# Two attention stages, then a capacity-limited mixture of experts

A Trainium2 kernel in Tile, and a series of changes to it. Each change is traced through the code, then its result is given.

Phase A walks 64 tiles of 128 tokens and computes attention among the features of each head. In eight steps `c` per tile, TensorE forms scores in PSUM `pair` tiles, ScalarE takes their exponentials, and `sums` contracts them with `V` and moves the results through `Ss` into `nd`. For the columns `own`, VectorE, GpSimd and ScalarE work out part of the attention token by token into the `part` tiles, and `invert` adds these to `nd`. The tables `head`, `fill_a` and `fill_b` place such jobs, for tiles from two before the current one to the next, between the matmuls. The framework derives the waits from tile accesses, with a few manual dependencies beside them, and phases B and C then compute the second attention with the expert choice and the experts themselves.

## The inputs

The reference program's inputs, by name, type and shape:

~~~text
L0_attn_x: float32 [8, 1024, 256]
L0_attn_Wq: float32 [256, 1024]
L0_attn_bq: float32 [1024]
L0_attn_Wk: float32 [256, 1024]
L0_attn_bk: float32 [1024]
L0_attn_Wv: float32 [256, 1024]
L0_attn_bv: float32 [1024]
L0_attn_Wo: float32 [1024, 256]
L0_attn_bo: float32 [256]
L0_ffn_in_proj_w: float32 [768, 256]
L0_ffn_in_proj_b: float32 [768]
L0_ffn_out_proj_w: float32 [256, 256]
L0_ffn_out_proj_b: float32 [256]
L0_ffn_ln1_g: float32 [256]
L0_ffn_ln1_b: float32 [256]
L0_ffn_ln2_g: float32 [256]
L0_ffn_ln2_b: float32 [256]
L0_ffn_wg: float32 [256, 8]
L0_ffn_w1: float32 [8, 256, 1024]
L0_ffn_b1: float32 [8, 1024]
L0_ffn_w2: float32 [8, 1024, 256]
L0_ffn_b2: float32 [8, 256]
~~~

## The kernel

This version passes the check below. Parts that the changes do not touch are left out, as marked.

~~~python
from contextlib import ExitStack
import concourse.bass as bass
import concourse.tile as tile
from concourse import mybir
from concourse.masks import make_identity, make_upper_triangular
from concourse._compat import with_exitstack
FP = mybir.dt.float32
BF = mybir.dt.bfloat16
I32 = mybir.dt.int32
ET = mybir.EngineType
AF = mybir.ActivationFunctionType
ALU = mybir.AluOpType
AX = mybir.AxisListType
PSUM = bass.MemoryType.PSUM
P = 128
D = 256
DC = D // P
H1, C1 = 16, 64
HID = H1 * C1
L, N = 8, 1024
NT = L * N // P
NJ = N // P
E, FF = 8, 1024
FC = FF // P
CAP = L * N // E
PB = P // L
HW2 = 64
RW = 2 * D + 1
EARLY = 2
EPS = 1e-5
MASKED = 1e30
@with_exitstack
def fused_kernel(ctx: ExitStack, tc: tile.TileContext, a: dict, out: bass.AP):
    nc = tc.nc
    const = ctx.enter_context(tc.tile_pool(name="const", bufs=1))
    small = ctx.enter_context(tc.tile_pool(name="small", bufs=4))
    ident = const.tile([P, P], FP, name="ident")
    make_identity(nc, ident)
    mhalf = const.tile([P, 1], FP, name="mhalf")
    nc.gpsimd.memset(mhalf, -0.5)
    dram = ctx.enter_context(tc.tile_pool(name="dram", bufs=1, space=bass.MemoryType.DRAM))
    x1_d = dram.tile([L * N, D], FP, name="x1_d")
    lg_d = dram.tile([NJ, P, L, E], FP, name="lg_d")
    rows_d = dram.tile([L * N, RW], FP, name="rows_d")
    def norm_scalars(r, rs=None):
        st = small.tile([P, 6], FP, name="st")
        nc.vector.bn_stats(out=st, in_=r)
        mv = small.tile([P, 2], FP, name="mv")
        nc.vector.bn_aggr(out=mv, in_=st)
        ve = small.tile([P, 1], FP, name="ve")
        nc.gpsimd.tensor_scalar(ve, mv[:, 1:2], EPS, None, ALU.add)
        if rs is None:
            rs = small.tile([P, 1], FP, name="rs")
        nc.gpsimd.tensor_tensor(rs, ve, mhalf, ALU.pow)
        return mv[:, 0:1], rs
    both = ctx.enter_context(tc.tile_pool(name="both", bufs=1))
    share = {
        "wk": both.tile([P, DC, HID], FP, name="wk"),
        "wq": both.tile([P, DC, HID], FP, name="wq"),
        "wv": both.tile([P, DC, HID], FP, name="wv"),
        "bias": both.tile([P, 2, HID + 4 * E], FP, name="bias"),
        "V": both.tile([P, 2, H1, 4, 32], FP, name="V0"),
        "R": both.tile([P, 4, 8, C1], FP, name="R0"),
        "bqk": both.tile([P, 4], FP, name="bqk"),
        "in_b_v": both.tile([P, D + E], FP, name="row_in_b_v"),
        "wg": both.tile([P, DC, E], FP, name="wg"),
        "ww": both.tile([P, DC, 3, E], FP, name="ww"),
        "wrow": both.tile([P, 2, E], FP, name="wrow"),
        "mean": both.tile([P, E], FP, name="mean"),
        **{n: both.tile([P, DC], FP, name=f"col_{n}") for n in ("ln1_g", "ln1_b", "out_b")},
        "rep": both.tile([P, L, PB], BF, name="rep"),
        "other": both.tile([P, L, PB], BF, name="other"),
# ... lines 73 to 83 left out
    def matrix(t, axes):
        return t.rearrange(f"p {axes} -> p ({axes})")[:, : FC * D * (2 if axes == "j h u c" else 1)].rearrange("p (f d) -> p f d", d=D)
    V = matrix(share["V"], "j h u c")
# ... lines 87 to 92 left out
    late = ctx.enter_context(tc.tile_pool(name="late", bufs=1))
    keep = {
        "w12": late.tile([P, DC, E, D], FP, name="w12"),
        "acc": late.tile([P, E, D], FP, name="acc"),
        "hot": late.tile([P, E, NT], FP, name="hot"),
        "gain": late.tile([P, D], FP, name="gain"),
        "red": late.tile([P, NT], FP, name="red"),
# ... lines 100 to 104 left out
def constants(nc, late, keep):
    def new(name, shape):
        keep[name] = late.tile(shape, FP, name=name)
        return keep[name]
    def count(name, shape, pattern, base, step):
        nc.gpsimd.iota(
            new(name, shape), pattern=pattern, base=base, channel_multiplier=step, allow_small_or_imprecise_dtypes=True
        )
# ... lines 113 to 124 left out
def phase_a(tc, a, ident, x1_d, norm_scalars, share, view):
    nc = tc.nc
    G = 4
    NR = 4
# ... lines 129 to 152 left out
    with (
        tc.tile_pool(name="aw", bufs=1) as wp,
        tc.tile_pool(name="ax", bufs=2) as xp,
        tc.tile_pool(name="aone", bufs=1) as op,
        tc.tile_pool(name="atok", bufs=2) as tp,
        tc.tile_pool(name="apair", bufs=3, space=PSUM) as pq,
        tc.tile_pool(name="aps", bufs=1, space=PSUM) as pps,
        tc.manual_schedule(),
    ):
# ... lines 162 to 164 left out
        def load(t):
            xT = xp.tile([P, DC, P], FP, name="xT")
            nc.sync.dma_start(xT, xT_d[:, :, t * P : (t + 1) * P])
            xT_of[t] = xT
# ... lines 169 to 178 left out
        bv = wp.tile([P, HID // P], FP, name="bv")
# ... lines 180 to 182 left out
        wo = wp.tile([P, HID // P, D], FP, name="wo")
        nc.sync.dma_start(wo, a["Wo"].rearrange("(c p) d -> p c d", p=P))
        bo = wp.tile([P, D], FP, name="bo")
        nc.scalar.dma_start(bo, a["bo"].partition_broadcast(P))
        spare = [[wp.tile([P, 2, 512], FP, name=f"e{i}{j}") for j in range(2)] for i in range(3)]
        sel = wp.tile([P, 4, 32], BF, name="sel")
        late = wp.tile([P, 32], BF, name="late")
# ... lines 190 to 198 left out
        HH = HID // 2
        lim = {}
        for n, big in (("hi", 3e38), ("lo", -3e38)):
            lim[n] = wp.tile([P, HH], BF, name=f"lim_{n}")
            nc.vector.memset(lim[n], big)
            nc.vector.memset(lim[n].rearrange("p (h c) -> p h c", c=C1)[:, :, 0:1], -big)
        odd = wp.tile([P, 1], FP, name="odd")
        nc.vector.tensor_reduce(odd, ident.rearrange("p (t s) -> p s t", s=2)[:, 1, :], AX.X, ALU.add)
        minus = wp.tile([P, 4], FP, name="minus")
# ... lines 208 to 211 left out
        NV = 2 * H1 - TC // C1
        Rs, Ls, Vs = [], [], []
        for i in range(2):
            Ls.append(wp.tile([P, 16, 4, 32], FP, name=f"L{i}"))
            R = wp.tile([P, 4, 8, C1], FP, name=f"R{i}") if i else share["R"]
            nc.gpsimd.memset(R, 0.0)
            Rs.append(R)
            V = wp.tile([P, NV, 4, 32], FP, name=f"V{i}") if i else share["V"].rearrange("p j h u c -> p (j h) u c")[:, :NV]
# ... lines 220 to 223 left out
        def preset(i):
            nc.vector.tensor_copy(Ls[i], minus[:, None, :, None].to_broadcast([P, 16, 4, 32]))
        preset(0)
        event = wp.tile([1, 1], FP, name="event")
        wait = mybir.DependencyInfo(mybir.DependencyClass.Sync, mybir.DependencyReason.DATA)
        nd = wp.tile([P, 2, HID], FP, name="nd")
        Ss = [wp.tile([P, 4, 2 * G, C1], FP, name=f"S{i}") for i in range(2)]
        nc.gpsimd.memset(Ss[0][:, :, 2 * G - 2 :, 0:32], 0.0)
        nc.gpsimd.memset(Ss[1][:, :, :3, 0:32], 0.0)
        part = {w: wp.tile([P, 2, TC // 2], FP, name=f"part{w}") for w in (16, 8, 4, 2, 1)}
# ... lines 234 to 236 left out
        def proj_k(t, half):
            if half == 0:
                state["k", t] = xp.tile([P, HID], FP, name="k")
            k = state["k", t]
            cols = slice(half * 512, half * 512 + 512)
            ps = pps.tile([P, 512], FP, name="ps")
            for c in range(DC):
                nc.tensor.matmul(ps, xT_of[t][:, c, :], w["k"][:, c, cols], start=c == 0, stop=c == DC - 1)
            nc.vector.tensor_tensor(k[:, cols], ps, bias["k"][:, cols], ALU.add)
        def proj_v(t, half):
            if half == 0:
                state["vT", t] = op.tile([P, HID // P, P], FP, name="vT")
            vT = state["vT", t]
            ps = pps.tile([P, 512], FP, name="ps")
# ... lines 251 to 266 left out
        def spread_v(t, ww, half):
            src = state["vT", t].rearrange("p i (w u a b) -> p i w u a b", w=2, u=4, a=4)
            for qd in (2 * half, 2 * half + 1):
                r, at, n = qd // 2, H1 * (qd % 2), 8 - qd % 2 * (2 + qd // 2)
                V = Vs[ww][:, at + r : at + r + 2 * n - 1 : 2].rearrange("p i u (a b) -> p i u a b", a=4)
                for aa in range(4):
                    nc.vector.tensor_copy(
                        V[32 * aa : 32 * aa + 32, :, :, aa, 0:4],
                        src[32 * qd : 32 * qd + 32, :n, ww, :, aa, :],
                    )
        def proj_q(t, half):
            qm = state["qm", t]
            cols = slice(half * 512, half * 512 + 512)
            ps = pps.tile([P, 512], FP, name="ps")
            for c in range(DC):
                nc.tensor.matmul(ps, xT_of[t][:, c, :], w["q"][:, c, cols], start=c == 0, stop=c == DC - 1)
            nc.vector.scalar_tensor_tensor(
                qm[:, 0, cols], ps, C1**-0.5, bias["q"][:, cols], ALU.mult, ALU.add
            )
        def extrema(t, half):
            if half == 0:
                state["qm", t] = xp.tile([P, 2, HID], FP, name="qm")
            k = state["k", t]
            cols = slice(half * HH, half * HH + HH)
            hi = state["qm", t][:, 1, cols]
            nc.vector.tensor_tensor_scan(hi, lim["hi"], k[:, cols], 0.0, ALU.min, ALU.max)
            lo = op.tile([P, HH], FP, name="lo")
            state["scan", t, half] = nc.vector.tensor_tensor_scan(lo, lim["lo"], k[:, cols], 0.0, ALU.max, ALU.min)
            state["lo", t, half] = lo
        def products(t, half):
            qm = state["qm", t]
            cols = slice(half * HH, half * HH + HH)
            hi, lo = qm[:, 1, cols], state["lo", t, half]
            nc.gpsimd.tensor_tensor(hi, hi, qm[:, 0, cols], ALU.mult)
            nc.gpsimd.tensor_tensor(lo, lo, qm[:, 0, cols], ALU.mult)
        def maxima(t, half):
            hi, lo = state["qm", t][:, 1, half * HH : half * HH + HH], state["lo", t, half]
            nc.vector.tensor_tensor(hi, hi, lo, ALU.max)
        def build(t, r):
# ... lines 306 to 308 left out
            R = Rs[r % 2].rearrange("(x b s) c h i -> x b s c (h i)", b=4, s=2)
            q = state["qm", t][tok].rearrange("(x b) s f -> x b s f", b=4)
            moved = []
            for b in range(4):
                for s in range(2):
                    moved.append((None, nc.gpsimd.dma_start(R[:, b, s, b, :], q[:, b, s, cols])))
            Lt = Ls[r % 2].rearrange("(u a b s) g c j -> u a b s g c j", u=4, a=4, b=4)
            k = state["k", t][tok].rearrange("(u a b) (g j) -> u a b g j", u=4, a=4, j=32)
            for u in range(4):
                for aa in range(4):
                    queue = nc.scalar if t + r == 0 and aa % 2 else nc.sync
                    one = queue.dma_start(
                        Lt[u, aa, :, 0, :, aa, :], k[u, aa, :, 16 * g : 16 * g + 16, :]
# ... lines 322 to 324 left out
        def gather(r):
            one = nc.gpsimd.memset(event, 0.0)
            for _, dma in state["moved"]:
                tc.add_manual_dep(one.ins, dma.ins.name, wait, reason="operands")
            state["ready", r % 2] = one, state["moved"]
        def scores(t, c, which):
            r = c // 2
            R, Lt = Rs[r % 2], Ls[r % 2]
            h0 = (c % 2) * G
            pair = [pq.tile([P, 2, 512], FP, name="pair") for _ in range(2)]
            bank = [pair[u // 2][:, u % 2, :] for u in range(4)]
            work = plan[c % 4][which]
            n = max(w[2] for w in work)
            starts, at = {}, 0
            for h, jb, m, mask in work:
                starts[h] = at
                at += 4 * m
            fill = [starts[w[0]] for w in work if w[3]]
            masked = [w[0] for w in work if w[3]]
            a0, a1 = fill[0], fill[-1] + 4 * n
            for h, jb, m, mask in sorted(work, key=lambda w: w[3]):
                if h == masked[0]:
                    for u in range(4):
                        pr = slice(32 * u, 32 * u + 32)
                        nc.tensor.matmul(
                            bank[u][:, a0:a1].rearrange("p (n i) -> p n i", i=n)[:, :, 0:32],
# ... lines 351 to 356 left out
                for u in range(4):
                    pr = slice(32 * u, 32 * u + 32)
                    one = nc.tensor.matmul(
                        bank[u][:, starts[h] : starts[h] + 4 * m].rearrange("p (b i) -> p b i", i=m),
                        Lt[pr, 2 * (h0 + h) + jb].rearrange("p a j -> p (a j)"),
                        R[pr, :, h0 + h, 64 - m :],
                        start=not mask,
                        stop=not mask or h == masked[-1],
# ... lines 365 to 367 left out
                    tc.add_manual_dep(one.ins, ready.ins.name, wait, reason="operands")
# ... lines 369 to 372 left out
            for i in range(2):
                nc.scalar.activation(es[i][:, :, :at], pair[i][:, :, :at], AF.Exp)
            state["e", t, c, which] = es, starts
        def sums(t, c, which):
            ww, g = divmod(c, 4)
            h0 = g * G
            ps = pps.tile([P, 512], FP, name="sum")
            alone = which == "inner"
            heads = inner[g] if alone else (2 * which, 2 * which + 1)
            groups = (2,) if alone else (which, 2)
            spans, at = [], 0
            for h in heads:
                hp = h0 + h
                v = 2 * slot[hp // 2] + hp % 2
                todo = [(k, w) for k in groups for w in plan[g][k] if w[0] == h]
                width = max(w[2] for _, w in todo)
                dst = ps[:, at : at + 4 * width].rearrange("p (b i) -> p b i", b=4)
                spans.append((at, width))
                at += 4 * width
                for x, (k, (_, jb, n, _)) in enumerate(todo):
                    e, starts = state["e", t, c, k]
                    for u in range(4):
                        nc.tensor.matmul(
                            dst[32 * u : 32 * u + 32, :, width - n :],
                            Vs[ww][:, H1 * jb + v, u, :],
                            e[u // 2][:, u % 2, starts[h] : starts[h] + 4 * n].rearrange("p (b i) -> p b i", b=4),
                            start=x == 0,
                            stop=x == len(todo) - 1,
                            skip_group_check=True,
                        )
            last = alone or which == 1 and g not in inner
            if not alone:
                spare.append(state.pop(("e", t, c, which))[0])
            if last:
                spare.append(state.pop(("e", t, c, 2))[0])
            S = Ss[g // 2]
            to = G * (g % 2) + heads[0]
            pieces = [(0, 2)] if spans[0][1] == spans[1][1] else [(0, 1), (1, 1)]
            for x, nh in pieces:
                start, width = spans[x]
                nc.scalar.copy(
                    S[:, :, to + x : to + x + nh, C1 - width :].rearrange("p b h i -> p h b i"),
                    ps[:, start : start + 4 * nh * width].rearrange("p (h b i) -> p h b i", h=nh, b=4),
                )
            if alone and c == 6 and t + 1 < NT:
                token_v_more(t + 1, ps, 2 * P)
            if last and g % 2 == 1:
                tok = nd[64 * ww : 64 * ww + 64].rearrange("(x b) s f -> x b s f", b=4)
                Sx = S.rearrange("(x b) c h i -> x b c (h i)", b=8)
                for b in range(4):
                    for s in range(2):
                        nc.gpsimd.dma_start(
                            tok[:, b, s, (h0 - G) * C1 : (h0 + G) * C1], Sx[:, 4 if s else b, b, :]
                        )
        def token_v(t, ps):
            for i in range(2):
                nc.tensor.transpose(ps[:, (2 + i) * P : (3 + i) * P], state["vT", t][:, HID // P - 2 + i, :], ident)
            state["vt", t] = op.tile([P, TC], FP, name="vt")
            state["pv", t] = ps
        def token_v_more(t, ps, at):
            for x, (ch, r) in enumerate(((2, slice(96, 128)), (5, slice(0, 32)))):
                nc.tensor.matmul(
                    ps[:, at + 32 * x : at + 32 * x + 32],
                    state["vT", t][:, slot[ch], :],
                    ident[:, r],
                    start=True,
                    stop=True,
                )
            for x in range(2):
                nc.scalar.copy(
                    state["vt", t][:, (TC - 32) * x : (TC - 32) * x + 32], ps[:, at + 32 * x : at + 32 * x + 32]
                )
        def token_v_out(t):
            nc.scalar.copy(state["vt", t][:, 32 : TC - 32], state["pv", t][:, 2 * P :])
        def token_row(row, level, second):
            w, b, nb = level
            if w:
                return row.rearrange("p (b z i) -> p b z i", z=2, i=w)[:, b : b + nb, second, :]
            return row
        def token_tiles(t, n):
            tiles = []
            flat, at = None, 0
            for w, b, nb in levels[n]:
                if w > 1:
                    if flat is None:
                        size = sum(x * x * y for x, _, y in levels[n] if x > 1)
                        flat = (tp if n != "F" else op).tile([P, size], FP, name="s" if n != "F" else "s4")
                    s = flat[:, at : at + nb * w * w].rearrange("p (b i j) -> p b i j", b=nb, i=w)
                    at += nb * w * w
                else:
                    s = part[w][:, 1, :]
                    s = s[:, :, None] if w else s
                tiles.append(s)
            state["s", t, n] = flat, tiles
        def token_scores(t, n):
            token_tiles(t, n)
            for level, s in zip(levels[n], state["s", t, n][1]):
                w = level[0]
                k, q = token_row(state["k", t][:, own], level, 0), token_row(state["qm", t][:, 0, own], level, 1)
                if w > 1:
                    shape = [P, level[2], w, w]
                    k, q = k[:, :, None, :].to_broadcast(shape), q[:, :, :, None].to_broadcast(shape)
                nc.vector.tensor_tensor(s, k, q, ALU.mult)
        def token_less(t, n):
            for level, s in zip(levels[n], state["s", t, n][1]):
                w = level[0]
                m = token_row(state["qm", t][:, 1, own], level, 1)
                if w > 1:
                    m = m[:, :, :, None].to_broadcast([P, level[2], w, w])
                one = nc.gpsimd.tensor_tensor(s, s, m, ALU.subtract)
                if n == "A" and t + 1 < NT:
                    tc.add_manual_dep(one.ins, state["scan", t + 1, 0].ins.name, wait, reason="behind the scans")
        def token_exp(t, n):
            flat, tiles = state["s", t, n]
            nc.scalar.activation(flat, flat, AF.Exp)
            for level, s in zip(levels[n], tiles):
                if level[0] < 2:
                    nc.scalar.activation(s, s, AF.Exp)
        def token_weigh(t, n):
            for level, s in zip(levels[n], state["s", t, n][1]):
                w, b, nb = level
                v = token_row(state["vt", t], level, 0)
                if w < 2:
                    num = part[w][:, 0, :]
                    nc.vector.tensor_tensor(num[:, :, None] if w else num, s, v, ALU.mult)
                    continue
                nc.vector.tensor_reduce(token_place(level, 1), s, AX.X, ALU.add)
                nc.vector.tensor_tensor(s, s, v[:, :, None, :].to_broadcast([P, nb, w, w]), ALU.mult)
        def token_place(level, z):
            w, b, nb = level
            return part[w][:, z, :].rearrange("p (b i) -> p b i", i=w)[:, b : b + nb, :]
        def token_sums(t, n):
            for level, s in zip(levels[n], state["s", t, n][1]):
                if level[0] > 1:
                    nc.vector.tensor_reduce(token_place(level, 0), s, AX.X, ALU.add)
        columns = (slice(0, T0), own, slice(T0 + TC, HID))
        def invert(t, n):
            if n == 0:
                state["att", t] = op.tile([P, HID], FP, name="att")
            att = state["att", t]
            cols = columns[n]
            if n == 1:
                both = nd[:, :, own]
                nc.vector.tensor_tensor(both, both, corner, ALU.add)
                for w, p in part.items():
# ... lines 518 to 520 left out
                    nc.vector.tensor_tensor(rows, rows, p.rearrange("p s (b i) -> p s b i", i=w), ALU.add)
            nc.vector.reciprocal(att[:, cols], nd[:, 1, cols])
        def divide(t, n):
            att, cols = state["att", t], columns[n]
            nc.vector.tensor_tensor(att[:, cols], att[:, cols], nd[:, 0, cols], ALU.mult)
        def store(t):
            nc.sync.dma_start(x1_d[t * P : (t + 1) * P, :], state["x1o", t])
        def turn(t):
            state["attT", t] = op.tile([P, HID // P, P], FP, name="attT")
            ps = pq.tile([P, 2, 512], FP, name="pair").rearrange("p a (c t) -> p (a c) t", t=P)
            for c in range(HID // P):
                nc.tensor.transpose(ps[:, c, :], state["att", t][:, c * P : (c + 1) * P], ident)
            nc.scalar.copy(state["attT", t], ps)
        def residual(t):
            xr = op.tile([P, D], FP, name="xr")
            nc.sync.dma_start(xr, x_d[:, t, :])
            state["xr", t] = xr
        def residual_bias(t):
            xr = state["xr", t]
            nc.gpsimd.tensor_tensor(xr, xr, bo, ALU.add)
        def output_v(t):
            ps = pps.tile([P, 512], FP, name="ps")
            if t + 1 < NT:
                token_v(t + 1, ps)
            if 0 < t <= NT:
                state["po", t - 1] = ps
                output(t - 1, 0)
        def output_o(t):
            if t > 0:
                output(t - 1, 1)
            if t + 1 < NT:
                token_v_out(t + 1)
        def output(t, half):
            attT, ps = state["attT", t], state["po", t]
            for c in range(4 * half, 4 * half + 4):
                nc.tensor.matmul(
                    ps[:, :D], attT[:, c, :], wo[:, c, :], start=c == 0, stop=c == HID // P - 1
                )
            if half == 1:
                r = op.tile([P, D], FP, name="r")
                nc.vector.tensor_tensor(r, ps[:, :D], state["xr", t], ALU.add)
                state["r", t] = r, norm_scalars(r)
        def normal(t):
            r, (mean, rs) = state["r", t]
            o = op.tile([P, D], FP, name="x1o")
            nc.vector.tensor_scalar(o, r, mean, rs, ALU.subtract, ALU.mult)
            state["x1o", t] = o
# ... lines 568 to 581 left out
        def lead_mask():
            rep, other = share["rep"], share["other"]
            nc.vector.memset(rep, 0.0)
            nc.vector.memset(other, 0.0)
            for h in range(2):
                r = slice(h * HW2, h * HW2 + PB)
                nc.vector.tensor_copy(rep[r], ident[r, None, r].to_broadcast([PB, L, PB]))
                nc.vector.tensor_scalar(other[r], rep[r], -1.0, MASKED, ALU.add, ALU.mult)
            bqk = share["bqk"]
            nc.vector.tensor_scalar(bqk[:, 0:2], bqk[:, 0:2], HW2**-0.5, None, ALU.mult)
        def lead_logits():
            def column(n):
                return share[n][:, :, None].to_broadcast([P, DC, E])
            ww, wg, mean, wrow = (share[n] for n in ("ww", "wg", "mean", "wrow"))
            ones = share["wk"][:, 0, HID - P :]
            nc.vector.memset(ones, 1.0)
            w = ww[:, :, 0, :]
            nc.vector.tensor_tensor(w, wg, column("ln1_g"), ALU.mult)
            ps = pq.tile([P, 2, 512], FP, name="pair")
# ... lines 601 to 604 left out
            nc.vector.tensor_copy(view["wi"][:, :, 3 * D :], w)
            nc.vector.tensor_tensor(ww[:, :, 1, :], w, column("out_b"), ALU.mult)
            nc.vector.tensor_tensor(ww[:, :, 2, :], wg, column("ln1_b"), ALU.mult)
            for c in range(DC):
                nc.tensor.matmul(
                    ps[:, 1, : 2 * E],
                    ones,
                    ww[:, c, 1:, :].rearrange("p k e -> p (k e)"),
                    start=c == 0,
                    stop=c == DC - 1,
# ... lines 615 to 617 left out
        def lead_turn(k):
            ps = pq.tile([P, 2, 512], FP, name="pair")
            for i in range(4):
                for c in range(DC):
                    n = 2 * (i % 2) + c
                    nc.tensor.transpose(
                        ps[:, i // 2, n * P : (n + 1) * P], view["x"][0][:, 4 * k + i, c * P : (c + 1) * P], ident
                    )
            for i in range(4):
                (nc.scalar.copy if i % 2 else nc.vector.tensor_copy)(
                    view["xT"][:, :, :, 4 * k + i, :],
                    ps[:, i // 2, (i % 2) * D : (i % 2 + 1) * D].rearrange("p (c b n) -> p c b n", c=DC, n=PB),
                )
        def lead_qk(c, which):
            xT = view["xT"].rearrange("p c b l n -> p c (b l n)")
            ch = which * DC + c
            ps = pq.tile([P, 2, 512], FP, name="pair")
            for half in range(2):
                for d in range(DC):
                    nc.tensor.matmul(
                        ps[:, half, :],
                        view["wi"][:, d, ch * P : (ch + 1) * P],
                        xT[:, d, half * 512 : half * 512 + 512],
                        start=d == 0,
                        stop=d == DC - 1,
                    )
            nc.scalar.activation(
                view["qk"][:, c, which, :],
                ps.rearrange("p h n -> p (h n)"),
                AF.Identity,
                bias=share["bqk"][:, ch : ch + 1],
                scale=1.0 if which else HW2**-0.5,
            )
        def lead_v(k):
            xT = view["xT"].rearrange("p c b l n -> p c b (l n)")
            ps = pq.tile([P, 2, 512], FP, name="pair")
# ... lines 654 to 689 left out
        head = {
            1: [("", token_less, "A"), ("", token_less, "B")],
            5: [("", token_less, "C")],
        }
        fill_a = {
            0: [("", spread_v, 1, 0), ("", spread_v, 1, 1)],
            2: [("-", residual)],
            3: [("", token_less, "F"), ("+", products, 0)],
            4: [("+", maxima, 0)],
            5: [("+", products, 1), ("-", residual_bias)],
            6: [("--", normal), ("+", maxima, 1)],
            7: [("", token_sums, "C")],
        }
# ... lines 703 to 708 left out
        fill_b = {
            0: [("+", extrema, 0)],
            1: [("-", invert, 2), ("-", token_sums, "F"), ("-", invert, 1), ("-", divide, 1)],
            2: [("", token_scores, "F"), ("", token_weigh, "A"), ("", token_weigh, "B")],
            3: [("", token_sums, "A"), ("", token_sums, "B"), ("", token_scores, "C"), ("-", divide, 2)],
            4: [("-", turn), ("+", extrema, 1)],
            5: [("", token_weigh, "F"), ("+", spread_v, 0, 0), ("+", spread_v, 0, 1)],
            6: [("", token_weigh, "C")],
            7: [("+", token_scores, "A"), ("", invert, 0), ("+", token_scores, "B"), ("", divide, 0)],
        }
        def side(t, job):
            if job is None:
                return
            which, fn, *args = job
            tt = t + {"+": 1, "": 0, "-": -1, "--": -2, "all": 0}[which]
            if 0 <= tt < NT or which == "all":
                fn(tt, *args)
        proj_k(0, 0)
        extrema(0, 0)
        proj_q(0, 0)
        products(0, 0)
        maxima(0, 0)
        build(0, 0)
        gather(0)
# ... lines 733 to 735 left out
        proj_v(0, 1)
        spread_v(0, 0, 0)
        spread_v(0, 0, 1)
        token_v(0, pps.tile([P, 512], FP, name="ps"))
        token_v_more(0, state["pv", 0], 0)
        token_v_out(0)
        preset(1)
        extrema(0, 1)
        products(0, 1)
        maxima(0, 1)
        token_scores(0, "A")
        token_scores(0, "B")
        before = None
        for t in range(NT + 1):
            live, more = t < NT, t + 1 < NT
            for c in range(8):
                mixed = c % 4 in inner
                first = inner[c % 4][0] == 0 if mixed else 0
                for job in head.get(c, ()):
                    side(t, job)
                if live:
                    scores(t, c, 2)
                if c % 2 == 1 and (live and c < 7 or more):
                    gather((c + 1) // 2 % 4)
                if live and c % 2 == 0 and c < 6:
                    build(t, c // 2 + 1)
                elif c == 6 and more:
                    build(t + 1, 0)
                if before is not None:
                    sums(*before)
                    before = None
                if c == 6 and t + 2 < NT:
                    load(t + 2)
                if c == 7 and t > 1:
                    store(t - 2)
                for job in fill_a.get(c, ()):
# ... lines 772 to 779 left out
                if live:
                    if c % 4 > 1:
                        sums(t, c - 1, "inner")
                    if not mixed:
                        scores(t, c, 1)
                        sums(t, c, 0)
                    before = (t, c, int(first) if mixed else 1)
                for job in fill_b.get(c, ()):
                    side(t, job)
# ... lines 789 to 792 left out
def phase_b(tc, a, ident, x1_d, rows_d, lg_d, keep, norm_scalars, share, view):
    nc = tc.nc
    HW = 64
    B = P // L
    NB = P // B
    with (
        tc.tile_pool(name="bw", bufs=1) as wp,
        tc.tile_pool(name="bgroup", bufs=2) as gp,
        tc.tile_pool(name="bx", bufs=1) as xp,
        tc.tile_pool(name="bwork", bufs=2) as kp,
        tc.tile_pool(name="bsc", bufs=2, space=PSUM) as p2,
        tc.tile_pool(name="bps", bufs=1, space=PSUM) as p1,
        tc.tile_pool(name="bfill", bufs=3, space=PSUM) as pf,
        tc.manual_schedule(),
    ):
        wi, bqk, rep, other = view["wi"], share["bqk"], share["rep"], share["other"]
        ww, wrow = share["ww"], share["wrow"]
        rows = {"in_b_v": share["in_b_v"]}
        for n in ("out_b", "ln1_g", "ln1_b", "ln2_b"):
            rows[n] = wp.tile([P, D + E], FP, name=f"row_{n}")
            nc.scalar.dma_start(rows[n][:, :D], a[n].partition_broadcast(P))
        wout = wp.tile([P, DC, D + E], FP, name="wout")
        nc.sync.dma_start(wout[:, :, :D], a["out_wT"].rearrange("(c p) f -> p c f", p=P))
        outw = wp.tile([P, DC, D], FP, name="outw")
        nc.sync.dma_start(outw, a["out_w"].rearrange("(c p) f -> p c f", p=P))
        b1 = wp.tile([P, FC, E], FP, name="b1")
        nc.sync.dma_start(b1, a["b1T"].rearrange("(c p) e -> p c e", p=P))
        w12, acc = keep["w12"], keep["acc"]
        nc.gpsimd.memset(acc, 0.0)
        nc.sync.dma_start(acc[0:1].rearrange("p e d -> p (e d)"), a["b2"].rearrange("(o e) d -> o (e d)", o=1))
        G = {("x", 0): view["x"][0], ("x", 1): view["x"][1], ("qk", 0): view["qk"], ("v", 0): view["v"]}
# ... lines 824 to 827 left out
        def beside():
            ps = pf.tile([P, 512], FP, name="fill")
# ... lines 830 to 839 left out
        def load_x(j):
            G["x", j] = view["x"][j % 3] if j % 3 < 2 else xp.tile([P, L, D], FP, name="x")
            nc.sync.dma_start(G["x", j], x1_v[j])
        def turn_x(j, l0):
            if l0 == 0:
                G["xT", j] = view["xT"]
                G["qk", j] = xp.tile([P, DC, 2, N], FP, name="qk") if j % 2 else view["qk"]
            ps = pf.tile([P, 512], FP, name="fill")
# ... lines 848 to 858 left out
        def project_qk(j, c, which, half):
# ... lines 860 to 862 left out
            ps = pf.tile([P, 512], FP, name="fill")
# ... lines 864 to 874 left out
        def project_v(j, b):
            xT = G["xT", j].rearrange("p c b l n -> p c b (l n)")
            if b == 0:
                G["v", j] = xp.tile([P, NB, D + E], FP, name="v") if j % 2 else view["v"]
            ps = pf.tile([P, 512], FP, name="fill")
# ... lines 880 to 886 left out
        def move_logits(j):
            for l in range(L):
                nc.sync.dma_start(
                    lg_d[j].rearrange("(b n) l e -> l n b e", n=B)[l],
                    G["v", j][l * B : (l + 1) * B, :, D:],
                )
            G["lg", j] = xp.tile([P, L, E], FP, name="lg", bufs=2)
            nc.sync.dma_start(G["lg", j], lg_d[j])
        def scores(j, c, ib):
            qk = G["qk", j]
            sc = p2.tile([P, 2, 512], FP, name="sc")
# ... lines 898 to 918 left out
            mx = kp.tile([P, 8], FP, name="mx")
            nc.vector.tensor_reduce(mx, sc.rearrange("p h (b k) -> p (h b) k", b=4), AX.X, ALU.max)
            nc.vector.tensor_scalar(mx, mx, -1.0, None, ALU.mult)
            s = kp.tile([P, 8, P], FP, name="s")
            sm = kp.tile([P, 8], FP, name="sm")
# ... lines 924 to 934 left out
        def normed(state):
            sc, mx, s, sm = state
            nc.vector.reciprocal(sm, sm)
            nc.vector.tensor_tensor(s, s, sm[:, :, None].to_broadcast([P, 8, P]), ALU.mult)
        def turn_s(state):
            pt, s = state[0], state[2]
            for g in range(8):
                nc.tensor.transpose(pt[:, g // 4, (g % 4) * P : (g % 4 + 1) * P], s[:, g, :], ident)
            sT = kp.tile([P, 8, P], FP, name="sT")
            nc.scalar.copy(sT, pt)
            return sT
        def weighted(j, c, ib, sT):
            if c == 0 and ib == 0:
                G["oT", j] = gp.tile([P, DC, L, P], FP, name="oT")
            ps = pf.tile([P, 512], FP, name="fill")
# ... lines 950 to 964 left out
        def residual(j, l0):
            xb = kp.tile([P, 2, D], FP, name="xb")
            nc.gpsimd.tensor_tensor(
                xb, G["x", j][:, l0 : l0 + 2, :], rows["out_b"][:, None, :D].to_broadcast([P, 2, D]), ALU.add
            )
            G["xb", j, l0] = xb
        def output(j, l):
            if l == 0:
                G["rs", j] = gp.tile([P, L], FP, name="rs")
            if l % 2 == 0:
                G["r", j, l] = kp.tile([P, 2, D], FP, name="r"), G["xb", j, l], []
            r, xb, scalars = G["r", j, l - l % 2]
            r, xb = r[:, l % 2, :], xb[:, l % 2, :]
            ps = pf.tile([P, 512], FP, name="fill")
# ... lines 979 to 986 left out
        def normal(j, l0):
            r, _, sc = G["r", j, l0]
            yx = kp.tile([P, 2, 2 * D], FP, name="yx")
# ... lines 990 to 1005 left out
        def over_experts(v):
            return v[:, :, None].to_broadcast([P, L, E])
        def exps(j):
            lg = G["lg", j]
            nc.vector.tensor_tensor(lg, lg, over_experts(G["rs", j]), ALU.mult)
            nc.vector.tensor_tensor(lg, lg, wrow[:, None, 1, :].to_broadcast([P, L, E]), ALU.add)
            top = kp.tile([P, L], FP, name="top")
            nc.vector.tensor_reduce(top, lg, AX.X, ALU.max)
            nc.vector.tensor_tensor(lg, lg, over_experts(top), ALU.subtract)
            nc.scalar.activation(lg, lg, AF.Exp)
        def choice(j):
            lg = G["lg", j]
            total = kp.tile([P, L], FP, name="total")
# ... lines 1019 to 1021 left out
            gate = kp.tile([P, L, 1], FP, name="gate")
# ... lines 1023 to 1029 left out
        def load_expert(e, piece, w1=True):
            f0 = piece * 2 * P
            G["we", e, piece] = []
            for n in ("w1", "w2") if w1 else ("w2",):
                w = kp.tile([P, 2, D], FP, name=n)
                src = a["w1T" if n == "w1" else n][e, f0 : f0 + 2 * P, :]
                nc.sync.dma_start(w, src.rearrange("(c p) d -> p c d", p=P))
                G["we", e, piece].append(w)
        def expert(e, piece):
            w1, w2 = G["we", e, piece]
            if piece == 0:
                G["pw", e] = p1.tile([P, 512], FP, name="pw")
# ... lines 1042 to 1059 left out
        def expert_bias(e, piece):
            for i in range(2):
                fc = piece * 2 + i
                nc.vector.scalar_tensor_tensor(
                    acc[:, e, :], G["we", e, piece][-1][:, i, :], b1[:, fc, e : e + 1], acc[:, e, :], ALU.mult, ALU.add
                )
        def fills(j):
            o = [[], [], [], []]
            nxt, prv = j + 1, j - 1
            N = nxt < NJ
            O = prv >= 0
            X = 0 <= j < E - EARLY
            def put(part, ok, fn, *args):
                if ok:
                    o[part].append((fn, *args))
# ... lines 1075 to 1131 left out
                def some(k):
                    for _ in range(k):
                        if work and not (n == 0 and before and work[0][0] is output):
                            fn, *args = work.pop(0)
                            fn(*args)
# ... lines 1137 to 1166 left out
def phase_c(tc, a, ident, rows_d, keep, out, view):
    nc = tc.nc
    ST = CAP // P
    Q = 4
    NQ = NT // Q
    with (
        tc.tile_pool(name="cone", bufs=1) as op,
        tc.tile_pool(name="cwork", bufs=4) as kp,
        tc.tile_pool(name="crow", bufs=6) as gp,
        tc.tile_pool(name="cnorm", bufs=3) as np_,
        tc.tile_pool(name="cp", bufs=3, space=PSUM) as pp,
        tc.tile_pool(name="cw", bufs=1, space=PSUM) as pw,
        tc.tile_pool(name="cq", bufs=4, space=PSUM) as pq,
        tc.manual_schedule(),
    ):
        hot, red, first, place = keep["hot"], keep["red"], keep["first"], keep["place"]
        flat = hot.rearrange("p e t -> p (e t)")
        def new(name, shape=(P, NT)):
            return op.tile(list(shape), FP, name=name)
        def tt(o, x, y, alu):
            nc.vector.tensor_tensor(o, x, y, alu)
        ex = {e: view["experts"][e % 3] for e in range(EARLY, EARLY + 3)}
        wait = mybir.DependencyInfo(mybir.DependencyClass.Sync, mybir.DependencyReason.DATA)
        def load(e, halves=(0, 1), behind=None):
            if 0 in halves:
                ex[e] = view["experts"][e % 3]
            for h in halves:
                fs = slice(h * FC // 2, (h + 1) * FC // 2)
                for w, n in zip(ex[e], ("w1T", "w2")):
                    one = nc.sync.dma_start(w[:, fs, :], a[n][e].rearrange("(c p) d -> p c d", p=P)[:, fs, :])
                    if behind is not None:
                        tc.add_manual_dep(one.ins, behind.ins.name, wait, reason="transfers in turn with the rows")
        halves = [(e, h) for e in range(EARLY + 4, E) for h in range(2)]
        def load_behind(q):
            if q % 2 == 0 and halves:
                e, h = halves.pop(0)
                load(e, (h,), st["turned", q])
        def expert(e, fc):
            w1, w2 = ex[e]
            if fc == 0:
                ex["w", e] = pw.tile([P, DC * D], FP, name="pw")
# ... lines 1208 to 1222 left out
        def some(k):
            for _ in range(k):
                if pieces:
                    expert(*pieces.pop(0))
        p_in = pp.tile([P, 512], FP, name="ps")
        nc.tensor.matmul(p_in, keep["before"], flat, start=True, stop=True)
        p_tot = pp.tile([P, 512], FP, name="ps")
# ... lines 1230 to 1243 left out
        p_over = pp.tile([P, 512], FP, name="ps")
# ... lines 1245 to 1269 left out
        ALL = [P, NT, E]
# ... lines 1271 to 1292 left out
        K, KD = 8, 2
        p_tok = pq.tile([P, 512], FP, name="pr")
        column = keep["column"]
        for k in range(NT // K):
            ts = slice(K * k, K * k + K)
            is_low = np_.tile([P, K, P], BF, name="is_low")
# ... lines 1299 to 1304 left out
            is_high = np_.tile([P, K, NT], BF, name="is_high")
# ... lines 1306 to 1311 left out
            both = np_.tile([P, K, 2, NT], BF, name="both")
# ... lines 1313 to 1332 left out
        token = op.tile([P, NT], I32, name="token")
# ... lines 1334 to 1340 left out
        gap = op.tile([1, 1], FP, name="gap")
        def gather(q, i):
            if i == 0:
                st["g", q] = gp.tile([P, Q, RW], FP, name="g")
# ... lines 1345 to 1351 left out
        def turned(q, pair):
            g = st["g", q]
            pt = pp.tile([P, 512], FP, name="ps")
# ... lines 1355 to 1360 left out
            xT = kp.tile([P, 4, P], FP, name="xT")
# ... lines 1362 to 1364 left out
        def product(q, pair):
            e = Q * q // ST
            xT = st["xT", q, pair]
            pr = pq.tile([P, 512], FP, name="pr")
# ... lines 1369 to 1387 left out
        def spread(q, k, i, row):
            turn = q + 1 + k
            if turn not in moments:
                moments[turn] = kp.tile([P, 2, Q, 2], FP, name="mv"), set()
            moments[turn][1].add(k)
            s6 = kp.tile([P, 6], FP, name="s6")
            nc.vector.bn_stats(out=s6, in_=row)
            nc.vector.bn_aggr(out=moments[turn][0][:, k, i, :], in_=s6)
        def blend(q, pair):
            g, pr = st["g", q], st["pr", q, pair]
            if pair == 0:
                st["gate", q] = kp.tile([P, Q], FP, name="gate")
                tt(st["gate", q], g[:, :, 2 * D], valid[:, Q * q : Q * q + Q], ALU.mult)
                st["z", q] = np_.tile([P, Q, D], FP, name="z")
# ... lines 1402 to 1412 left out
        def roots(turn):
            if turn in moments:
                mv, ks = moments[turn]
                mv = mv[:, min(ks) : max(ks) + 1]
                h = kp.tile([P, 2, Q], FP, name="h")[:, : len(ks)]
                nc.scalar.activation(h, mv[:, :, :, 1], AF.Sqrt, bias=keep["quarter"], scale=0.25)
                st["h", turn] = mv, h, min(ks)
        def scales(turn):
            if turn in moments:
                mv, h, k0 = st["h", turn]
                n = mv.shape[1]
                ve = kp.tile([P, 2, Q], FP, name="ve")[:, :n]
                rs = kp.tile([P, 2, Q], FP, name="rs")[:, :n]
                nm = kp.tile([P, 2, Q], FP, name="nm")[:, :n]
# ... lines 1427 to 1433 left out
        def normed(k, q):
            src, dst = st["zn"[k], q], np_.tile([P, Q, D], FP, name="no"[k])
            rs, nm = st["scale", k, q]
            for i in range(Q):
                nc.scalar.activation(
                    dst[:, i, :], src[:, i, :], AF.Identity, bias=nm[:, i : i + 1], scale=rs[:, i : i + 1]
                )
            st["no"[k], q] = dst
        def join(q):
            n = st["n", q]
            tt(n, n, keep["gain"][:, None, :].to_broadcast([P, Q, D]), ALU.mult)
            tt(n, n, st["g", q][:, :, D : 2 * D], ALU.add)
            for i in range(Q):
                spread(q, 1, i, n[:, i, :])
# ... lines 1448 to 1492 left out
def kernel(**inputs):
# ... lines 1494 to 1522 left out
    aps = {
        n[len("in_") :]: nc.dram_tensor(n, w.shape, mybir.dt.from_np(w.dtype), kind="ExternalInput").ap()
        for n, w in arrays.items()
    }
    out = nc.dram_tensor("out", (L * N, D), FP, kind="ExternalOutput").ap()
# ... lines 1528 to 1532 left out
~~~

## The check

Each version is built for the chip and then run in the instruction-level simulator with its race detector on. The run must end, and the outputs must be finite and agree with the reference within bounds. A version can fail by a data race (a PSUM bank conflict among them), a semaphore race, a deadlock, NaN or inf, wrong values, a read of memory that it has not written, or a refusal by the build. The simulator fills memory that was never written with NaN and refuses most reads of bytes that still belong to an earlier tile. Tile gives a tile its slot at its first write; tiles of one tag take their slots in the order in which the code first writes them, while other ready work may be reordered; a deadlock over slots is found when the kernel is built.

## Change 1, to the kernel above

~~~diff
--- before.py
+++ after.py
@@ -405,6 +405,9 @@
                 spare.append(state.pop(("e", t, c, which))[0])
             if last:
                 spare.append(state.pop(("e", t, c, 2))[0])
+            also = alone and c == 6 and t + 1 < NT
+            if also:
+                token_v_more(t + 1, ps, 2 * P)
             S = Ss[g // 2]
             to = G * (g % 2) + heads[0]
             pieces = [(0, 2)] if spans[0][1] == spans[1][1] else [(0, 1), (1, 1)]
@@ -414,16 +417,21 @@
                     S[:, :, to + x : to + x + nh, C1 - width :].rearrange("p b h i -> p h b i"),
                     ps[:, start : start + 4 * nh * width].rearrange("p (h b i) -> p h b i", h=nh, b=4),
                 )
-            if alone and c == 6 and t + 1 < NT:
-                token_v_more(t + 1, ps, 2 * P)
+            if also:
+                token_v_more_out(t + 1, ps, 2 * P)
             if last and g % 2 == 1:
-                tok = nd[64 * ww : 64 * ww + 64].rearrange("(x b) s f -> x b s f", b=4)
-                Sx = S.rearrange("(x b) c h i -> x b c (h i)", b=8)
-                for b in range(4):
-                    for s in range(2):
-                        nc.gpsimd.dma_start(
-                            tok[:, b, s, (h0 - G) * C1 : (h0 + G) * C1], Sx[:, 4 if s else b, b, :]
-                        )
+                state["back"] = ww, g
+                if c != 1:
+                    bring_back(t)
+        def bring_back(t):
+            ww, g = state["back"]
+            S, h0 = Ss[g // 2], g * G
+            tok = nd[64 * ww : 64 * ww + 64].rearrange("(x b) s f -> x b s f", b=4)
+            Sx = S.rearrange("(x b) c h i -> x b c (h i)", b=8)
+            cols = slice((h0 - G) * C1, (h0 + G) * C1)
+            for b in range(4):
+                nc.gpsimd.dma_start(tok[:, b, 0, cols], Sx[:, b, b, :])
+            nc.gpsimd.dma_start(nd[64 * ww : 64 * ww + 64, 1, cols], Sx[:, 4])
         def token_v(t, ps):
             for i in range(2):
                 nc.tensor.transpose(ps[:, (2 + i) * P : (3 + i) * P], state["vT", t][:, HID // P - 2 + i, :], ident)
@@ -438,6 +446,7 @@
                     start=True,
                     stop=True,
                 )
+        def token_v_more_out(t, ps, at):
             for x in range(2):
                 nc.scalar.copy(
                     state["vt", t][:, (TC - 32) * x : (TC - 32) * x + 32], ps[:, at + 32 * x : at + 32 * x + 32]
@@ -689,16 +698,14 @@
         }
         head = {
             1: [("", token_less, "A"), ("", token_less, "B")],
-            5: [("", token_less, "C")],
         }
         fill_a = {
             0: [("", spread_v, 1, 0), ("", spread_v, 1, 1)],
+            1: [("-", invert, 2), ("-", token_sums, "F")],
             2: [("-", residual)],
-            3: [("", token_less, "F"), ("+", products, 0)],
-            4: [("+", maxima, 0)],
-            5: [("+", products, 1), ("-", residual_bias)],
+            3: [("", bring_back), ("+", products, 0)],
+            5: [("", token_less, "C"), ("+", products, 1), ("-", residual_bias)],
             6: [("--", normal), ("+", maxima, 1)],
-            7: [("", token_sums, "C")],
         }
         middle = {
             1: [("", token_exp, "A")],
@@ -738,6 +745,7 @@
         spread_v(0, 0, 1)
         token_v(0, pps.tile([P, 512], FP, name="ps"))
         token_v_more(0, state["pv", 0], 0)
+        token_v_more_out(0, state["pv", 0], 0)
         token_v_out(0)
         preset(1)
         extrema(0, 1)
~~~

The change issues the `token_v_more` matmuls before the copies out of `ps`, moves the transfers into `nd` to `bring_back`, deferred for `c == 1`, and edits `head` and `fill_a`. Two things are to be checked: whether `state["back"]` and `Ss` still hold the deferred group when `bring_back` runs, and whether `maxima`, `token_less` and `token_sums` still run for every half and level before their results are read.

`sums(t, 1, "inner")` runs in step 2 with `g` equal to 1. It sets `state["back"]` to (0, 1) and, as `c` is 1, leaves the transfers to `fill_a[3]`. In between, `sums` only handles `c` 2, whose `g` is 2: it sets no `state["back"]` and writes `Ss[1]`. `Ss[0]` is next written in step 4, so the deferred group is intact.

The diff deletes `token_less` "F", `maxima` 0 and `token_sums` "C" from `fill_a` and adds none of them elsewhere; `fill_b` sums only F, A and B. For widths above 1, plane 0 of `part`, `token_place(level, 0)`, is written by `token_sums` alone, while `token_weigh` writes plane 1. C's blocks of plane 0 therefore stay unwritten.

At `t` 1, step 1, `invert(0, 1)` walks `part.items()` and adds both planes of each tile to `nd`. At the first tile that holds a block of C it reads the gap. The other lost jobs and the doubled `invert` 2 and `token_sums` "F" leave no byte unwritten, so this read stops the run first.

Verdict: it reads memory that it has not written, or goes out of bounds.

Result: the version read memory that it had not written, or went out of bounds.

~~~text
RuntimeError: Attempt to read data for sbuf tensor part8_184 (id: 51) accessed memory that's partially uninitialized
~~~

## Change 2, to the kernel above

~~~diff
--- before.py
+++ after.py
@@ -431,12 +431,8 @@
             state["pv", t] = ps
         def token_v_more(t, ps, at):
             for x, (ch, r) in enumerate(((2, slice(96, 128)), (5, slice(0, 32)))):
-                nc.tensor.matmul(
-                    ps[:, at + 32 * x : at + 32 * x + 32],
-                    state["vT", t][:, slot[ch], :],
-                    ident[:, r],
-                    start=True,
-                    stop=True,
+                nc.tensor.transpose(
+                    ps[:, at + 32 * x : at + 32 * x + 32], state["vT", t][r, slot[ch], :], ident[r, r]
                 )
             for x in range(2):
                 nc.scalar.copy(
~~~

The change replaces the two matmuls of `token_v_more`, which contract all 128 partitions against `ident[:, r]`, with transposes of the 32 partitions `r` against `ident[r, r]`. Two things are to be checked: whether operands starting at partition 96 or 0 are accepted and yield the same 128 by 32 values, and whether the transposes leave everything else still needed in the bank of `ps` intact.

The slices `r` are 96 to 127 and 0 to 31. The TensorE page of the Trainium skill ("TensorE: Matmul & The Clock Gate") takes the row tile from the operands' start partition and allows 0, 32, 64 and 96. `ident[:, r]` is zero outside the rows `r`, so the old contraction picked those 32 partitions of `vT`; transposing them against `ident[r, r]` gives the same 128 by 32 values.

The other columns of the bank belong to finished groups, and nothing accumulates on them afterwards. The two transposes themselves, however, use the row tiles at 96 and at 0. Each writes 128 partitions, all four quadrants of the one bank of `ps`, at columns `at` to `at + 31` and the 32 after them.

Neither reads what the other writes, and only their place in the PE queue separates them. Row tiles of one tiling mode run concurrently, and the skill's PSUM page ("PSUM — Partial Sum Buffer") forbids two of them in one bank and quadrant without synchronisation: at four or more columns the chip raises an error. `token_v_more(0, state["pv", 0], 0)` already issues this unordered pair.

Verdict: it fails with a data race.

Result: the version failed with a data race.

~~~text
PsumBankConflict: PSUM bank conflict (core 0): PE WRITE(ps_274) and the earlier PE WRITE(ps_274) both use PSUM bank 6, partitions 0-31, and nothing orders them: the earlier instruction is PE instruction #27 and engine PE is only synchronized with PE instructions through #24. PSUM collision: two Tensor Engine matmuls from different row tiles (stationary operands at SBUF partitions 96 and 0, tiling mode 32x128) write the same PSUM bank quadrant (partitions 0-127 and 0-127) without ordering. The PE array runs different row tiles of one tiling mode concurrently; on trn2 this is NRT error 1004 (PSUM_COLLISION) at 4 or more fp32 columns per matmul and silently wrong sums at 1-2 columns. Order the two with a semaphore wait, or put them on different banks. (neuron-cc's scheduler fences such pairs, in a pass concourse does not run; Tile serializes the accesses to each PSUM bank.)
[cut]
~~~

## Change 3, to the kernel above

This one passes the check and is taken as given; later changes start from it.

~~~diff
--- before.py
+++ after.py
@@ -405,6 +405,9 @@
                 spare.append(state.pop(("e", t, c, which))[0])
             if last:
                 spare.append(state.pop(("e", t, c, 2))[0])
+            also = alone and c == 6 and t + 1 < NT
+            if also:
+                token_v_more(t + 1, ps, 2 * P)
             S = Ss[g // 2]
             to = G * (g % 2) + heads[0]
             pieces = [(0, 2)] if spans[0][1] == spans[1][1] else [(0, 1), (1, 1)]
@@ -414,16 +417,21 @@
                     S[:, :, to + x : to + x + nh, C1 - width :].rearrange("p b h i -> p h b i"),
                     ps[:, start : start + 4 * nh * width].rearrange("p (h b i) -> p h b i", h=nh, b=4),
                 )
-            if alone and c == 6 and t + 1 < NT:
-                token_v_more(t + 1, ps, 2 * P)
+            if also:
+                token_v_more_out(t + 1, ps, 2 * P)
             if last and g % 2 == 1:
-                tok = nd[64 * ww : 64 * ww + 64].rearrange("(x b) s f -> x b s f", b=4)
-                Sx = S.rearrange("(x b) c h i -> x b c (h i)", b=8)
-                for b in range(4):
-                    for s in range(2):
-                        nc.gpsimd.dma_start(
-                            tok[:, b, s, (h0 - G) * C1 : (h0 + G) * C1], Sx[:, 4 if s else b, b, :]
-                        )
+                state["back"] = ww, g
+                if c != 1:
+                    bring_back(t)
+        def bring_back(t):
+            ww, g = state["back"]
+            S, h0 = Ss[g // 2], g * G
+            tok = nd[64 * ww : 64 * ww + 64].rearrange("(x b) s f -> x b s f", b=4)
+            Sx = S.rearrange("(x b) c h i -> x b c (h i)", b=8)
+            cols = slice((h0 - G) * C1, (h0 + G) * C1)
+            for b in range(4):
+                nc.gpsimd.dma_start(tok[:, b, 0, cols], Sx[:, b, b, :])
+            nc.gpsimd.dma_start(nd[64 * ww : 64 * ww + 64, 1, cols], Sx[:, 4])
         def token_v(t, ps):
             for i in range(2):
                 nc.tensor.transpose(ps[:, (2 + i) * P : (3 + i) * P], state["vT", t][:, HID // P - 2 + i, :], ident)
@@ -438,6 +446,7 @@
                     start=True,
                     stop=True,
                 )
+        def token_v_more_out(t, ps, at):
             for x in range(2):
                 nc.scalar.copy(
                     state["vt", t][:, (TC - 32) * x : (TC - 32) * x + 32], ps[:, at + 32 * x : at + 32 * x + 32]
@@ -689,16 +698,14 @@
         }
         head = {
             1: [("", token_less, "A"), ("", token_less, "B")],
-            5: [("", token_less, "C")],
         }
         fill_a = {
             0: [("", spread_v, 1, 0), ("", spread_v, 1, 1)],
+            1: [("-", invert, 2), ("-", token_sums, "F")],
             2: [("-", residual)],
-            3: [("", token_less, "F"), ("+", products, 0)],
-            4: [("+", maxima, 0)],
-            5: [("+", products, 1), ("-", residual_bias)],
+            3: [("", bring_back), ("+", products, 0)],
+            5: [("", token_less, "C"), ("+", products, 1), ("-", residual_bias)],
             6: [("--", normal), ("+", maxima, 1)],
-            7: [("", token_sums, "C")],
         }
         middle = {
             1: [("", token_exp, "A")],
@@ -708,13 +715,13 @@
         }
         fill_b = {
             0: [("+", extrema, 0)],
-            1: [("-", invert, 2), ("-", token_sums, "F"), ("-", invert, 1), ("-", divide, 1)],
-            2: [("", token_scores, "F"), ("", token_weigh, "A"), ("", token_weigh, "B")],
+            1: [("-", invert, 1), ("-", divide, 1)],
+            2: [("", token_scores, "F"), ("", token_less, "F"), ("", token_weigh, "A"), ("", token_weigh, "B")],
             3: [("", token_sums, "A"), ("", token_sums, "B"), ("", token_scores, "C"), ("-", divide, 2)],
-            4: [("-", turn), ("+", extrema, 1)],
-            5: [("", token_weigh, "F"), ("+", spread_v, 0, 0), ("+", spread_v, 0, 1)],
+            4: [("-", turn), ("+", maxima, 0), ("+", extrema, 1), ("", token_weigh, "F")],
+            5: [("+", spread_v, 0, 0), ("+", spread_v, 0, 1)],
             6: [("", token_weigh, "C")],
-            7: [("+", token_scores, "A"), ("", invert, 0), ("+", token_scores, "B"), ("", divide, 0)],
+            7: [("", token_sums, "C"), ("+", token_scores, "A"), ("", invert, 0), ("+", token_scores, "B"), ("", divide, 0)],
         }
         def side(t, job):
             if job is None:
@@ -738,6 +745,7 @@
         spread_v(0, 0, 1)
         token_v(0, pps.tile([P, 512], FP, name="ps"))
         token_v_more(0, state["pv", 0], 0)
+        token_v_more_out(0, state["pv", 0], 0)
         token_v_out(0)
         preset(1)
         extrema(0, 1)
~~~

## Change 4, on top of change 3

~~~diff
--- before.py
+++ after.py
@@ -428,10 +428,11 @@
             S, h0 = Ss[g // 2], g * G
             tok = nd[64 * ww : 64 * ww + 64].rearrange("(x b) s f -> x b s f", b=4)
             Sx = S.rearrange("(x b) c h i -> x b c (h i)", b=8)
-            cols = slice((h0 - G) * C1, (h0 + G) * C1)
             for b in range(4):
-                nc.gpsimd.dma_start(tok[:, b, 0, cols], Sx[:, b, b, :])
-            nc.gpsimd.dma_start(nd[64 * ww : 64 * ww + 64, 1, cols], Sx[:, 4])
+                for s in range(2):
+                    nc.gpsimd.dma_start(
+                        tok[:, b, s, (h0 - G) * C1 : (h0 + G) * C1], Sx[:, 4 if s else b, b, :]
+                    )
         def token_v(t, ps):
             for i in range(2):
                 nc.tensor.transpose(ps[:, (2 + i) * P : (3 + i) * P], state["vT", t][:, HID // P - 2 + i, :], ident)
~~~

The change replaces the single transfer from `Sx[:, 4]` in `bring_back` with four, one per `b`, so that both planes of `nd` are filled in one loop over `b` and `s`. Two things are to be checked: whether the eight transfers cover the same rows and columns of `nd` from the same rows of `S`, and whether every later read of `nd` and overwrite of `S` waits for all of them.

`Sx` splits a partition of `S` as 8x + b and `tok` splits the 64 rows of `nd` as 4x + b, with x from 0 to 15. The removed transfer filled row 4x + c of plane 1 from partition 8x + 4, chunk c. With `s` 1 the new ones fill row 4x + b from `Sx[:, 4, b, :]`, partition 8x + 4, chunk b. Four values of `b` times 16 rows are the same 64 rows with the same sources. The columns stay 0 to 511 for `g` 1 and 512 to 1023 for `g` 3, and plane 0 is as it was.

The eight transfers write disjoint rows or planes, so they need no order among themselves. The Trainium skill's "DMA: Bandwidth & Descriptors" makes the completion semaphore the proof of landing, and the framework derives a wait on each transfer from the accesses to `nd` and `S`. `invert(t, 0)` in step 7 follows the calls of steps 3 and 6; `invert(t, 2)`, a pass later in step 1, follows those of steps 4 and 0. `Ss[0]` is rewritten from step 4, after the deferred call in step 3.

Verdict: it passes the check.

Result: the version passed the check.
